# A change to a kernel

A Trainium2 kernel in raw Bass. Each change is traced through the code before it is run; then its result is given, and at the end why.

## The inputs

From the reference program:

~~~python
kernel_name = 'mk_macaron_d1_jaxref_r8_d0baf5'
~~~

The reference program's inputs, by name, type and shape:

~~~text
L0_attn_x: float32 [4, 1024, 128]
L0_attn_w_q12: float32 [128, 256]
L0_attn_w_k12: float32 [128, 256]
L0_attn_w_v: float32 [128, 128]
L0_attn_lambda_q1: float32 [128]
L0_attn_lambda_k1: float32 [128]
L0_attn_lambda_q2: float32 [128]
L0_attn_lambda_k2: float32 [128]
L0_ffn_Wr: float32 [8, 128]
L0_ffn_br: float32 [8]
L0_ffn_W1: float32 [8, 512, 128]
L0_ffn_b1: float32 [8, 512]
L0_ffn_W2: float32 [8, 128, 512]
L0_ffn_b2: float32 [8, 128]
L0_ffn_gamma: float32 [128]
L0_ffn_beta: float32 [128]
~~~

## The kernel

This version passes the check below. Parts that the changes do not touch are left out, as marked.

~~~python
# ... lines 1 to 5 stand in the diff
I32 = mybir.dt.int32
ALU = mybir.AluOpType
ACT = mybir.ActivationFunctionType
AX_X = mybir.AxisListType.X
PE, DVE, ACTE = mybir.EngineType.PE, mybir.EngineType.DVE, mybir.EngineType.Activation
P = 128
class Steps:
    def __init__(self, eng, sem):
        self.eng, self.sem, self.n = eng, sem, 0
    def then(self, ins):
        ins.then_inc(self.sem, 1)
        self.n += 1
        self.eng.wait_ge(self.sem, self.n)
def macaron_kernel(nc, x_in, w_q12, w_k12, w_v, lq1, lk1, lq2, lk2, Wr, br, W1, b1, W2, b2, gamma, beta, out):
    BATCHES, S, D = x_in.shape
    E, F, _ = W1.shape
    TB = S // P
    NT = BATCHES * TB
    N = BATCHES * S
    FC = F // P
    PAIRS = 2 * TB
    GB = BATCHES // 2
    GN = GB * S
    REGION = GN + P
    ROW = D + 1
    GSLOTS = 2 * GN // P + E - 1
# ... lines 32 to 43 left out
    with ctx:
        def sb(name, cols, dt=F32, parts=P):
            return ctx.enter_context(nc.sbuf_tensor(name, [parts, cols], dt))
        def sem(name):
            return ctx.enter_context(nc.semaphore(name))
        banks = ctx.enter_context(nc.psum_tensor("banks", [P, 8 * 512], F32))
# ... lines 50 to 52 left out
        tgt = sb("tgt", NT * D)
# ... lines 54 to 56 left out
        gammab, betab = sb("gammab", D), sb("betab", D)
# ... lines 58 to 80 left out
        GT = GN // P
# ... lines 82 to 89 left out
        sum_r = sb("sum_r", TB * D)
# ... lines 91 to 95 left out
        p1 = [scratch[:, i * S:(i + 1) * S] for i in range(3)]
        p2 = [scratch[:, (3 + i) * S:(4 + i) * S] for i in range(2)]
# ... lines 98 to 111 left out
        cmp1, after, found = zb[:, 0:E * GT], lent(PAIRS * E), lent(PAIRS)
# ... lines 113 to 119 left out
        sums = [sum_r] + [scratch[:, free + i * TB * D:free + (i + 1) * TB * D] for i in range(BATCHES - 1)]
        nb = sb("nb", 2 * TB)
        l1, l2 = sb("l1", TB), sb("l2", TB)
# ... lines 123 to 125 left out
        (router_loaded, router_ready, w_loaded, small_loaded, masks_made, pool_step, dve_step, wT_ps, w1_sb, w2_sb, wr_ps,
         lam_in, lam_ps, lam_exp, ln_stats, ln_rstd, rows_ready, rows_copied, tgtT_ps, tgtT_sb, logits_ps, lg_read,
         gap_ready, gap_exp, cnt_ready, prefix_ps, slots_ready, table_ready, pads_sent,
# ... lines 129 to 135 stand in the diff
            "prefix_ps", "slots_ready", "table_ready", "pads_sent", "xT_ps", "xT_sb",
# ... lines 137 to 143 stand in the diff
        hT_first, w1_first, w1_rest = sem("hT_first"), sem("w1_first"), sem("w1_rest")
        x_loaded = [sem(f"x_loaded{b}") for b in range(BATCHES)]
        xt_loaded = [sem(f"xt_loaded{r}") for r in range(RING)]
        rows_sent = [sem(f"rows_sent{par}") for par in range(2)]
        went_by = sem("went_by")
        z_loaded = [sem(f"z_loaded{h}") for h in range(2)]
        y_sent = [sem(f"y_sent{r}") for r in range(RING)]
        y_written = [sem(f"y_written{r}") for r in range(RING)]
# ... lines 152 to 187 left out
        def expert_offset(eng, s):
            _, values = nc.values_load_multi_w_load_instructions(
                block_at[0:1, s:s + 1], engines=[eng], min_val=0, max_val=(E - 1) * BLOCK,
                skip_runtime_bounds_check_because="VectorE clamps the table to the last expert")
            return values[0]
# ... lines 193 to 195 left out
            r = T % RING
            return (y_written[r], sent(T, r)) if T - RING < SLOTS else (y_sent[r], sent(T, r) - sent(SLOTS, r))
# ... lines 198 to 203 stand in the diff
        MERGING = dict(zip(range(6), [1] * 6)) | {9: 2, 10: 2, 11: 2, 12: 1, 13: 2, 14: 2, 16: 1, 17: 1, 18: 1, 19: 1, 20: 2, 21: 2, 22: 1}
        STATS_AT, TURN_AT = 1, 9
# ... lines 206 to 211 stand in the diff
            eng.sem_inc(went_by, 1)
        block = ctx.enter_context(nc.Block())
        @block.sync
        def _(sp):
# ... lines 216 to 224 left out
            sp.dma_start(gammab[:, :], gamma.partition_broadcast(P)).then_inc(small_loaded, 16)
            sp.dma_start(betab[:, :], beta.partition_broadcast(P)).then_inc(small_loaded, 16)
# ... lines 227 to 233 left out
            def group_ready(p, g):
                sp.wait_ge(table_ready, 2 * p + g + 1)
                sp.wait_ge(pads_sent, 16 * (2 + E * (2 * p + g + 1)))
                for par in range(2):
                    sp.wait_ge(rows_sent[par], 16 * PAIRS * (2 * p + g + 1))
# ... lines 239 to 247 left out
            def write_y(s):
                r = s % RING
                wait_apart(sp, (y_sb, s + 1))
                sp.dma_start(yrows[s // GSLOTS][s % GSLOTS * P:(s % GSLOTS + 1) * P, :], ys[:, r * D:(r + 1) * D]).then_inc(y_written[r], 16)
            def all_sent(g):
                for r in range(RING):
                    sp.wait_ge(y_sent[r], sent(SLOTS + GSLOTS * (g + 1), r) - sent(SLOTS, r))
# ... lines 255 to 273 left out
            sp.wait_ge(dT_ps, TB * BATCHES)
# ... lines 275 to 289 left out
            for b in range(BATCHES):
                sp.wait_ge(x_done, b + 1)
                sp.dma_start(out_v[b], x[:, b * TB * D:(b + 1) * TB * D]).then_inc(stored, 16)
            sp.wait_ge(stored, 16 * BATCHES)
        @block.gpsimd
        def _(pool):
# ... lines 296 to 316 left out
            def rstd(n):
                wait_apart(pool, (ln_stats, n + 1))
                steps.then(pool.tensor_scalar(rs[n % LN], mv[n % LN][:, :, 1], EPS, 0.0, ALU.add, ALU.add))
# ... lines 320 to 329 stand in the diff
                for i in pieces:
                    j, k = i // 2, i % 2
                    pool.indirect_dma_start(rows[b // GB], bass.IndirectOffsetOnAxis(slot_v[:, b, j, k:k + 1], 0),
                                            rows_of(p, b)[:, j, k, :], None).then_inc(rows_sent[b % 2], 16)
            def gather(b, pieces):
                for i in pieces:
                    j, k = i // 2, i % 2
                    if i == 0:
                        wait_apart(pool, (found_rows, b + 1))
                    if i % TB == 0 and b:
                        wait_apart(pool, (z_used, 2 * b + i // TB - 1))
                    pool.indirect_dma_start(zb[:, i * D:(i + 1) * D], None, yrows[b // GB],
                                            bass.IndirectOffsetOnAxis(slot[:, b * PAIRS + i:b * PAIRS + i + 1], 0)).then_inc(z_loaded[i // TB], 16)
            def all_written(g):
                for r in range(RING):
                    wait_apart(pool, (y_written[r], sent(GSLOTS * (g + 1), r)))
# ... lines 346 to 352 left out
            def value_scale(b, g):
                pool.wait_ge(ss_ready, GROUPS * b + g + 1)
                part = slice(g * QG, (g + 1) * QG)
# ... lines 356 to 375 stand in the diff
                scatter(0, b)
            for s in range(SLOTS):
# ... lines 378 to 385 stand in the diff
                    i = s - GATHER_AT
                    gather(i // PAIRS, range(i % PAIRS, i % PAIRS + 1))
                if s in (MERGE_AT + 12, MERGE_AT + 22):
                    rstd(BATCHES + (s - MERGE_AT - 12) // 10)
# ... lines 390 to 439 stand in the diff
            act.dma_start(b1r, b1.rearrange("e (c f) -> (e c) f", f=P)).then_inc(router_loaded, 16)
            act.dma_start(brb[:, :], br.partition_broadcast(P)).then_inc(router_loaded, 16)
# ... lines 442 to 445 left out
            def normalise(dst, src, n, tiles=range(TB)):
                act.wait_ge(ln_rstd, n + 1)
                for j in tiles:
                    ins = act.activation(dst(j), src[:, j * D:(j + 1) * D], ACT.Identity, scale=rs[n % LN][:, j:j + 1], bias=nm[n % LN][:, j:j + 1])
                return ins
            def make_rows(p, b, n, tiles=range(TB)):
                if p:
                    act.wait_ge(rows_sent[b % 2], 16 * PAIRS * (BATCHES // 2 + b // 2))
                ins = normalise(lambda j: rows_of(p, b)[:, j, 0, 0:D], x[:, b * TB * D:(b + 1) * TB * D], n, tiles)
                if tiles[-1] == TB - 1:
                    ins.then_inc(rows_ready, 1)
            def make_xn(b, n, tiles=range(TB)):
                ins = normalise(lambda j: xn[b % 2][:, j * D:(j + 1) * D], x[:, b * TB * D:(b + 1) * TB * D], n, tiles)
                if tiles[-1] == TB - 1:
                    ins.then_inc(xn_ready, 1)
            def copy_rows(p, b):
                act.wait_ge(rows_ready, BATCHES * p + b + 1)
                rb = rows_of(p, b)[:, :, 0, 0:D]
                act.activation(rows_of(p, b)[:, :, 1, 0:D], rb, ACT.Copy)
                act.activation(tgt[:, b * TB * D:(b + 1) * TB * D].rearrange("p (j d) -> p j d", j=TB), rb, ACT.Copy).then_inc(rows_copied, 1)
            def copy_tgtT(a, i):
                act.wait_ge(tgtT_ps, 2 * a + i + 1)
                act.activation(tgtT[:, i * 512:(i + 1) * 512], bank(rows_bank(a)), ACT.Copy).then_inc(tgtT_sb, 1)
            def gap(a):
                act.wait_ge(gap_ready, a + 1)
                act.activation(ex[:, :], ex[:, :], ACT.Exp).then_inc(gap_exp, 1)
# ... lines 472 to 496 left out
            def copy_xnT(b):
                act.wait_ge(xnT_ps, b + 1)
                act.activation(xnTh[:, :], banks[:, 4 * 512:6 * 512], ACT.Copy).then_inc(xnTh_sb, 1)
            def copy_xm(b):
                for m in range(4):
                    act.wait_ge(xm_ps, 4 * b + m + 1)
                    act.activation(xmh[:, m * 512:(m + 1) * 512], bank(m), ACT.Copy).then_inc(xmh_sb, 1)
            def dT_copy(b, i):
                act.wait_ge(dT_ps, TB * b + i + 1)
                if b and i % QG == 0:
                    act.wait_ge(oT_ps, GROUPS * (b - 1) + i // QG + 1)
                act.activation(dT[i // QG].rearrange("p (k q) -> p k q", k=TB)[:, :, (i % QG) * P:(i % QG + 1) * P],
                               banks[:, 4 * 512:6 * 512].rearrange("p (k q) -> p k q", k=TB), ACT.Copy).then_inc(dT_sb, 1)
            def o_copy(b, g):
                act.wait_ge(oT_ps, GROUPS * b + g + 1)
                act.activation(oT[g], bank(6), ACT.Copy).then_inc(oT_sb, 1)
            def squares(b, g):
                act.wait_ge(o_ps, GROUPS * b + g + 1)
                for q in range(QG):
                    i = g * QG + q
                    ins = act.activation(oT[g][:, q * D:(q + 1) * D], bank(o_bank(b, g), q * P, (q + 1) * P), ACT.Square,
# ... lines 518 to 569 stand in the diff
                for j in tiles:
                    c = (f * TB + j) * 2
                    ins = act.activation(sums[f][:, j * D:(j + 1) * D], zs[f][:, 2 * j * D:(2 * j + 1) * D], ACT.Copy, scale=wts[:, c:c + 1])
                if tiles[-1] == TB - 1:
                    ins.then_inc(weighted, 1)
            def rescale(f, tiles):
                ins = normalise(lambda j: sums[f][:, j * D:(j + 1) * D], sums[f], 4 * BATCHES + f, tiles)
                if tiles[-1] == TB - 1:
                    ins.then_inc(scaled, 1)
# ... lines 579 to 586 left out
            for b in range(BATCHES):
# ... lines 588 to 591 left out
                if b == 1:
                    act.wait_ge(lam_ps, 1)
                    act.activation(lame[:, :], bank(5, 0, 2), ACT.Exp).then_inc(lam_exp, 1)
# ... lines 595 to 610 left out
            for s in range(-2, SLOTS):
# ... lines 612 to 623 left out
                for f in range(GB):
# ... lines 625 to 627 left out
                    scale = s - LAST_AT - 18 - 10 * f
# ... lines 629 to 634 left out
        def _(pe):
# ... lines 636 to 658 left out
            def turn_rows(a, i):
                pe.wait_ge(rows_ready, a + 1)
                if i:
                    pe.wait_ge(tgtT_sb, 2 * a + 1)
                elif a:
                    pe.wait_ge(tgtT_sb, 2 * a)
                    if rows_bank(a) == 7:
                        pe.wait_ge(slots_ready, a)
                for j in range(4):
                    ins = pe.transpose(bank(rows_bank(a), j * P, (j + 1) * P), rows_of(*divmod(a, BATCHES))[:, 4 * i + j, 0, 0:D], ident[:, :])
                ins.then_inc(tgtT_ps, 1)
            def logits(a):
                pe.wait_ge(tgtT_sb, 2 * a + 2)
                if a:
                    pe.wait_ge(slots_ready, a)
                lo = bank(7, 0, G).rearrange("p (e t) -> p e t", e=E)
                for j in range(TB):
                    ins = pe.matmul(lo[:, :, j], tgtT[:, j * P:(j + 1) * P], wrT[:, :], start=True, stop=True)
# ... lines 677 to 682 stand in the diff
                r = T % RING
                pe.wait_ge(xt_loaded[r], 16 * (T // RING + 1))
# ... lines 685 to 720 left out
            def multiply_M(b):
                pe.wait_ge(xnTh_sb, b + 1)
                pe.wait_ge(xnTl_sb, b + 1)
                for m in range(4):
                    if b:
                        pe.wait_ge(p_ready, 2 * TB * b - 1 + m // 2)
                    c, h = slice((m // 2) * D, (m // 2 + 1) * D), slice((m % 2) * 512, (m % 2 + 1) * 512)
                    three(bank(m), Mh[:, c], Ml[:, c], xnTh[:, h], xnTl[:, h]).then_inc(xm_ps, 1)
            def scores(b, i):
                for m in range(2):
# ... lines 731 to 736 stand in the diff
            def turn(b, i):
                t = TB * b + i
# ... lines 739 to 744 stand in the diff
            def values(b, g, half):
                if half == 0:
                    pe.wait_ge(dT_sb, TB * b + (g + 1) * QG)
                    if GROUPS * b + g:
                        pe.wait_ge(values_added, GROUPS * b + g)
                for k in range(half * TB // 2, (half + 1) * TB // 2):
                    ins = pe.matmul(bank(6), xn[b % 2][:, k * D:(k + 1) * D], dT[g][:, k * QG * P:(k + 1) * QG * P],
                                    start=(k == 0), stop=(k == TB - 1))
                if half:
                    ins.then_inc(oT_ps, 1)
# ... lines 755 to 760 left out
                ins.then_inc(o_ps, 1)
# ... lines 762 to 796 stand in the diff
            for i in range(2):
                turn_rows(0, i)
            for b in range(BATCHES):
                logits(b)
                prefix(b)
# ... lines 802 to 847 left out
        def _(dve):
# ... lines 849 to 855 left out
            def small_weights():
# ... lines 857 to 860 left out
                dve.tensor_tensor(lamp[:, 1:2], lamv[:, 2:3], lamv[:, 3:4], ALU.mult).then_inc(lam_in, 1)
# ... lines 862 to 869 left out
            def linked(ins):
                ins.then_inc(dve_step, 1)
                steps.n += 1
                wait_apart(dve, (dve_step, steps.n))
# ... lines 874 to 890 left out
            def read_logits(a):
                dve.wait_ge(logits_ps, a + 1)
                dve.tensor_tensor(by_expert(lg), bank(7, 0, G).rearrange("p (e t) -> p e t", e=E), over_tiles(brb), ALU.add).then_inc(lg_read, 1)
            def choose(a):
                dve.wait_ge(lg_read, a + 1)
# ... lines 896 to 906 left out
                dve.tensor_tensor(cnt[:, :], oh1[:, :], oh2[:, :], ALU.add).then_inc(cnt_ready, 1)
                dve.tensor_tensor(ex[:, :], m2[:, :], m1[:, :], ALU.subtract).then_inc(gap_ready, 1)
                yield
            def place(a, b):
                par, p = b % 2, a // BATCHES
                if p:
                    dve.wait_ge(rows_sent[par], 16 * PAIRS * (a // 2))
# ... lines 914 to 936 left out
                dve.tensor_copy(slot[:, b * PAIRS:(b + 1) * PAIRS], sf).then_inc(slots_ready, 1)
                yield
            def at_once(pieces):
                for _ in pieces:
                    pass
# ... lines 942 to 945 left out
            def table(g):
# ... lines 947 to 973 left out
            def find(b):
# ... lines 975 to 984 left out
                dve.wait_ge(rows_sent[b % 2], 16 * PAIRS * (b // GB + 1))
                dve.tensor_tensor(slot[:, b * PAIRS:(b + 1) * PAIRS], found[:, :], mine, ALU.add).then_inc(found_rows, 1)
                yield
            def stage_rest(T, at):
                if T == SLOTS:
                    dve.wait_ge(dT_ps, TB * BATCHES)
# ... lines 991 to 1000 left out
            def add_b2(T, at):
# ... lines 1002 to 1005 left out
                dve.tensor_tensor(ys[:, r * D:(r + 1) * D], y_at(T), blocks[:, B2_AT:][:, bass.ds(at, D)], ALU.add).then_inc(y_sb, 1)
# ... lines 1007 to 1019 left out
            def first_result(b, tiles, z, r):
                for j in tiles:
                    c = (b * TB + j) * D
                    ins = dve.scalar_tensor_tensor(r[:, j * D:(j + 1) * D], z[:, 2 * j * D:(2 * j + 1) * D], w(b, j, 0), tgt[:, c:c + D], ALU.mult, ALU.add)
                return ins
            def second_result(b, tiles, z, r):
                for j in tiles:
# ... lines 1027 to 1032 stand in the diff
                steps.then(first_result(b, tiles, zb, sum_r))
                second_result(b, tiles, zb, sum_r).then_inc(z_used, 1)
                dve.wait_ge(z_used, 2 * b + h + 1)
                return tile_stats(st_r, sum_tile, tiles)
            def center(n, r, tiles=range(TB)):
                dve.wait_ge(ln_stats, n + 1)
                for j in tiles:
# ... lines 1040 to 1048 left out
            def first_merge(n):
                pairs = [range(j, j + 2) for j in range(0, TB, 2)]
                for h in range(2):
# ... lines 1052 to 1056 left out
                    for t in half:
# ... lines 1058 to 1061 left out
                        yield
                    for t in half:
                        ins = tile_stats(st_r, sum_tile, t)
                        if t is pairs[-1]:
                            linked(ins)
                        yield
                batch_stats(st_r, n)
                yield
# ... lines 1070 to 1076 stand in the diff
                for t in pairs:
                    ins = tile_stats(st_x, x_tile(0), t)
                    if t is pairs[-1]:
                        linked(ins)
                    yield
                batch_stats(st_x, n + 1)
                yield
            def last_route(n):
                b, a = BATCHES - 1, 2 * BATCHES - 1
                add_values(b, 1)
                yield
                for t in (range(0, TB // 2), range(TB // 2, TB)):
                    ins = tile_stats(st_x, x_tile(b), t)
                    if t[-1] == TB - 1:
                        linked(ins)
                    yield
                batch_stats(st_x, n)
# ... lines 1094 to 1100 stand in the diff
                dve.wait_ge(ln_stats, n)
                for t in pairs:
                    ins = tile_stats(st_r, lambda j: sums[b][:, j * D:(j + 1) * D], t)
                    if t is pairs[-1]:
                        linked(ins)
                    yield
# ... lines 1107 to 1118 stand in the diff
                dve.wait_ge(xnTh_sb, b + 1)
                dve.tensor_tensor(xnTl[:, :], banks[:, 4 * 512:6 * 512], xnTh[:, :].bitcast(F32), ALU.subtract).then_inc(xnTl_sb, 1)
            def xm_rest(b):
                for m in range(4):
                    h = slice(m * 512, (m + 1) * 512)
                    dve.wait_ge(xmh_sb, 4 * b + m + 1)
                    dve.tensor_tensor(xml[:, h], bank(m), xmh[:, h].bitcast(F32), ALU.subtract).then_inc(xml_sb, 1)
            def add_values(b, g):
                dve.wait_ge(so_ready, GROUPS * b + g + 1)
                for q in range(QG):
                    i = g * QG + q
                    xi = x_tile(b)(i)
                    ins = dve.scalar_tensor_tensor(xi, bank(o_bank(b, g), q * P, (q + 1) * P), so[:, i:i + 1], xi, ALU.mult, ALU.add)
                ins.then_inc(values_added, 1)
                dve.wait_ge(values_added, GROUPS * b + g + 1)
            def attention(b, n):
                def maxima(i):
                    for m in range(2):
                        c = slice(2 * i + m, 2 * i + m + 1)
                        dve.wait_ge(s_ps, 2 * (TB * b + i) + m + 1)
                        dve.tensor_reduce(nb[:, c], banks[:, 2 * m * 512:(2 * m + 2) * 512], AX_X, ALU.max, negate=True).then_inc(nb_ready, 1)
                def difference(i):
                    c = slice(i, i + 1)
                    dve.wait_ge(p_ready, 2 * (TB * b + i) + 2)
                    if i % QG == QG - 1:
                        dve.reciprocal(r1[:, i - QG + 1:i + 1], l1[:, i - QG + 1:i + 1])
                    steps.then(dve.reciprocal(r2[:, c], l2[:, c]))
                    steps.then(dve.tensor_scalar(cc[:, c], l1[:, c], r2[:, c], nlam[:, 0:1], ALU.mult, ALU.mult))
                    pp = p1[(TB * b + i) % 3]
                    dve.scalar_tensor_tensor(pp, p2[i % 2], cc[:, c], pp, ALU.mult, ALU.add).then_inc(diff_ready, 1)
                last, after = b > 0, b < BATCHES - 1
# ... lines 1150 to 1185 stand in the diff
                x_stats(b, b)
            router_weights()
# ... lines 1188 to 1190 left out
            for b in range(BATCHES):
# ... lines 1192 to 1195 left out
                if b == 1:
                    at_once(table(0))
# ... lines 1198 to 1200 left out
            at_once(table(1))
            dve.wait_ge(M_ps, 1)
            steps.then(dve.tensor_scalar(Mh[:, :], bank(3, 0, 2 * D), SCALE, None, ALU.mult))
# ... lines 1204 to 1215 stand in the diff
            xnT_rest(0)
            xm_rest(0)
# ... lines 1218 to 1222 left out
            choosing, placing, tabling = choose(a), place(a, BATCHES - 1), table(1)
            ending = [last_sums(b, n + 1 + b) for b in range(BATCHES)]
            adding = [last_add(b) for b in range(BATCHES)]
            for s in range(-2, SLOTS + 1):
# ... lines 1227 to 1229 left out
                if s == TURN_AT + 3:
                    read_logits(a)
                if CHOOSE_AT <= s < CHOOSE_AT + 3:
                    next(choosing, None)
                    next(choosing, None)
                if CHOOSE_AT + 4 <= s < CHOOSE_AT + 7:
                    next(placing, None)
                    next(placing, None)
# ... lines 1238 to 1254 stand in the diff
        'L0_ffn_b2', 'L0_ffn_gamma', 'L0_ffn_beta']
_OUTS = [((4, 1024, 128), 'float32')]
def kernel(**inputs):
    import numpy as _np
    import concourse.bacc as _bacc
    from concourse import mybir as _mybir
    from concourse.bass_utils import run_bass_kernel_spmd as _run
# ... lines 1262 to 1273 left out
~~~

## The check

Each version is built for the chip and then run in the instruction-level simulator with its race detector on. The run must end, and the outputs must be finite and agree with the reference within bounds. A version can fail by a data race, a semaphore race, a deadlock, NaN or inf, wrong values, a read of memory that it has not written, or a refusal by the build. The simulator fills memory that was never written with NaN and refuses most reads of bytes that still belong to an earlier tile.

## Change 1, to the kernel above

~~~diff
--- before.py
+++ after.py
@@ -1,5 +1,6 @@
 import concourse.bass as bass
 from concourse import mybir
+import itertools
 from contextlib import ExitStack
 F32 = mybir.dt.float32
 F32R = mybir.dt.float32r
@@ -129,7 +130,7 @@
          xT_ps, xT_sb, hT_ps, hT_sb, y_ps, y_sb,
          z_used, xn_ready, xnT_ps, xnTh_sb, xnTl_sb, qkT_ps, qkT_sb, M_ps, M_sb, xm_ps, xmh_sb, xml_sb,
          s_ps, nb_ready, p_ready, diff_ready, dT_ps, dT_sb, oT_ps, oT_sb, o_ps, values_added, beta_added,
-         ss_ready, so_ready, weighted, token_added, scaled, gained, merged, x_done, stored) = (sem(n) for n in (
+         ss_ready, so_ready, weighted, scaled, x_done, stored) = (sem(n) for n in (
             "router_loaded", "router_ready", "w_loaded", "small_loaded", "masks_made", "pool_step", "dve_step", "wT_ps",
             "w1_sb", "w2_sb", "wr_ps", "lam_in", "lam_ps", "lam_exp", "ln_stats", "ln_rstd", "rows_ready",
             "rows_copied", "tgtT_ps", "tgtT_sb", "logits_ps", "lg_read", "gap_ready", "gap_exp", "cnt_ready",
@@ -137,7 +138,7 @@
             "hT_ps", "hT_sb", "y_ps", "y_sb", "z_used", "xn_ready",
             "xnT_ps", "xnTh_sb", "xnTl_sb", "qkT_ps", "qkT_sb", "M_ps", "M_sb", "xm_ps", "xmh_sb", "xml_sb",
             "s_ps", "nb_ready", "p_ready", "diff_ready", "dT_ps", "dT_sb", "oT_ps", "oT_sb", "o_ps",
-            "values_added", "beta_added", "ss_ready", "so_ready", "weighted", "token_added", "scaled", "gained", "merged", "x_done", "stored"))
+            "values_added", "beta_added", "ss_ready", "so_ready", "weighted", "scaled", "x_done", "stored"))
         zs_loaded = [sem(f"zs_loaded{b}") for b in range(BATCHES)]
         counts_ready = sem("counts_ready")
         found_rows = sem("found_rows")
@@ -198,6 +199,7 @@
         N_SMALL = 10
         GROUPS = TB // QG
         Y_BEHIND = 12
+        BETA_AT = 18
         FIND_AT = (8, GSLOTS + 1)
         GATHER_AT = GSLOTS + 1
         MERGE_AT = GATHER_AT + 9
@@ -206,6 +208,10 @@
         CHOOSE_AT = TURN_AT + 4
         PLACED_AT = CHOOSE_AT + 7
         LAST_AT = GSLOTS + 6
+        def halves_of(tiles):
+            return range(tiles * TB // 2, (tiles + 1) * TB // 2)
+        def choose_tile(b):
+            return 0 if b == BATCHES - 1 else 2
         def wait_apart(eng, *waits):
             for sem, v in waits:
                 eng.wait_ge(sem, v)
@@ -320,10 +326,6 @@
                 steps.then(pool.tensor_tensor(rs[n % LN], rs[n % LN], nhalf[:, :], ALU.pow))
                 steps.then(pool.tensor_tensor(nm[n % LN], mv[n % LN][:, :, 0], rs[n % LN], ALU.mult))
                 pool.tensor_scalar(nm[n % LN], nm[n % LN], -1.0, 0.0, ALU.mult, ALU.add).then_inc(ln_rstd, 1)
-            def add_beta(p, b):
-                pool.wait_ge(rows_ready, BATCHES * p + b + 1)
-                xb = x[:, b * TB * D:(b + 1) * TB * D].rearrange("p (j d) -> p j d", j=TB)
-                pool.tensor_tensor(xb, xb, betab[:, :].unsqueeze(1).broadcast_to([P, TB, D]), ALU.add).then_inc(beta_added, 1)
             def scatter(p, b, pieces=range(2 * TB)):
                 if pieces[0] == 0:
                     wait_apart(pool, (slots_ready, BATCHES * p + b + 1), (rows_copied, BATCHES * p + b + 1))
@@ -356,20 +358,6 @@
                 steps.then(pool.tensor_scalar(so[:, part], ss[:, part], OUT_GAIN / D, OUT_GAIN * EPS, ALU.mult, ALU.add))
                 steps.then(pool.tensor_tensor(so[:, part], so[:, part], nhalf[:, 0:QG], ALU.pow))
                 pool.tensor_tensor(so[:, part], so[:, part], r1[:, part], ALU.mult).then_inc(so_ready, 1)
-            def merge_add(b):
-                pool.wait_ge(scaled, b)
-                rb = sum_r[:, :].rearrange("p (j d) -> p j d", j=TB)
-                steps.then(pool.tensor_tensor(rb, rb, gammab[:, :].unsqueeze(1).broadcast_to([P, TB, D]), ALU.mult))
-                pool.wait_ge(beta_added, b + 1)
-                xb = x[:, b * TB * D:(b + 1) * TB * D]
-                pool.tensor_tensor(xb, xb, sum_r[:, :], ALU.add).then_inc(merged, 1)
-            def add_tokens(b):
-                pool.wait_ge(weighted, b + 1)
-                pool.tensor_tensor(sums[b][:, :], sums[b][:, :], tgt[:, b * TB * D:(b + 1) * TB * D], ALU.add).then_inc(token_added, 1)
-            def gain(b):
-                pool.wait_ge(scaled, BATCHES + b)
-                rb = sums[b][:, :].rearrange("p (j d) -> p j d", j=TB)
-                pool.tensor_tensor(rb, rb, gammab[:, :].unsqueeze(1).broadcast_to([P, TB, D]), ALU.mult).then_inc(gained, 1)
             for b in range(BATCHES):
                 rstd(b)
             for b in range(GB):
@@ -378,8 +366,6 @@
                 wait_apart(pool, (y_sb, s + 1))
                 if s < 2 * PAIRS:
                     scatter(0, GB + s // PAIRS, range(s % PAIRS, s % PAIRS + 1))
-                if 2 * PAIRS <= s < 2 * PAIRS + BATCHES:
-                    add_beta(0, s - 2 * PAIRS)
                 if s == GATHER_AT:
                     all_written(0)
                 if GATHER_AT <= s < GATHER_AT + 2 * PAIRS:
@@ -390,50 +376,43 @@
             all_written(1)
             n = BATCHES + 2
             for b in range(BATCHES):
-                if b > 1:
-                    scatter(1, b - 2, range(TB))
-                if b < BATCHES - 1:
+                last, after = b > 0, b < BATCHES - 1
+                if b == BATCHES - 1:
+                    scatter(1, b - 3, range(10, PAIRS))
+                if after:
                     rstd(n)
                     n += 1
-                    merge_add(b + 1)
-                if b:
+                if last:
                     value_scale(b - 1, 1)
-                if b < 2:
-                    gather(b + 2, range(TB))
-                if b > 1:
-                    scatter(1, b - 2, range(TB, 2 * TB))
-                for _ in range((b > 0) + (b < BATCHES - 1)):
+                    rstd(n)
+                    n += 1
+                if after:
+                    if b < 2:
+                        gather(b + 2, range(4))
                     rstd(n)
                     n += 1
                 if b < 2:
-                    gather(b + 2, range(TB, 2 * TB))
+                    gather(b + 2, range(4, PAIRS))
+                if b == 2:
+                    scatter(1, b - 2, range(10))
+                if b == BATCHES - 1:
+                    scatter(1, b - 2)
                 value_scale(b, 0)
-            scatter(1, BATCHES - 2, range(6))
             value_scale(BATCHES - 1, 1)
             assert n == 4 * BATCHES - 1
             for s in range(SLOTS):
                 send(s)
-                if s % 2 and s < 20:
-                    i = 6 + s // 2
-                    scatter(1, BATCHES - 2, range(i, i + 1))
+                if s < PAIRS:
+                    scatter(1, BATCHES - 2, range(s, s + 1))
                 if s == STATS_AT + 3:
                     rstd(n)
                 if PLACED_AT <= s < PLACED_AT + 2 * TB:
                     i = s - PLACED_AT
                     scatter(1, BATCHES - 1, range(i, i + 1))
-                if s in (GSLOTS + 1, GSLOTS + 2, GSLOTS + 3, GSLOTS + 4):
-                    add_beta(1, s - GSLOTS - 1)
-                if s in (LAST_AT + 4, LAST_AT + 8):
-                    add_tokens((s - LAST_AT) // 4 - 1)
                 if s in (LAST_AT + 15, LAST_AT + 25):
                     rstd(4 * BATCHES + (s - LAST_AT - 15) // 10)
-                if s in (LAST_AT + 19, LAST_AT + 29):
-                    gain((s - LAST_AT - 19) // 10)
-            for b in range(GB, BATCHES):
-                add_tokens(b)
             rstd(4 * BATCHES + 2)
             rstd(4 * BATCHES + 3)
-            gain(2)
         @block.scalar
         def _(act):
             act.dma_start(wr[:, :], Wr).then_inc(router_loaded, 16)
@@ -518,52 +497,63 @@
                                          scale=r1[:, i:i + 1], accum_out=ss[:, i:i + 1])
                 ins.then_inc(ss_ready, 1)
             def attention(b, n):
-                def probabilities(i):
+                def probabilities(i, m):
                     t = TB * b + i
-                    for m, (pp, ll) in enumerate(((p1[t % 3], l1), (p2[t % 2], l2))):
-                        act.wait_ge(nb_ready, 2 * t + m + 1)
-                        if m == 0 and t >= 3:
-                            act.wait_ge(dT_ps, t - 2)
-                        if m == 1 and t >= 2:
-                            act.wait_ge(diff_ready, t - 1)
-                        act.activation(pp, banks[:, 2 * m * 512:(2 * m + 2) * 512], ACT.Exp,
-                                       bias=nb[:, 2 * i + m:2 * i + m + 1], scale=1.0,
-                                       accum_out=ll[:, i:i + 1]).then_inc(p_ready, 1)
+                    pp, ll = ((p1[t % 3], l1), (p2[t % 2], l2))[m]
+                    act.wait_ge(nb_ready, 2 * t + m + 1)
+                    if m == 0 and t >= 3:
+                        act.wait_ge(dT_ps, t - 2)
+                    if m == 1 and t >= 2:
+                        act.wait_ge(diff_ready, t - 1)
+                    act.activation(pp, banks[:, 2 * m * 512:(2 * m + 2) * 512], ACT.Exp,
+                                   bias=nb[:, 2 * i + m:2 * i + m + 1], scale=1.0,
+                                   accum_out=ll[:, i:i + 1]).then_inc(p_ready, 1)
                 last, after = b > 0, b < BATCHES - 1
                 a = BATCHES + b - 1
                 for i in range(TB):
                     if b == 0 and i == 0:
                         for r in range(RING):
                             act.wait_ge(y_written[r], sent(SLOTS, r))
-                    probabilities(i)
+                    if last and i == 2:
+                        o_copy(b - 1, 1)
+                    if i == TB - 1:
+                        if last:
+                            copy_tgtT(a, 0)
+                        o_copy(b, 0)
+                        dT_copy(b, i - 2)
+                        if after:
+                            make_xn(b + 1, n + after + last, halves_of(1))
+                    probabilities(i, 0)
+                    if after and i == TB - 1:
+                        copy_xnT(b + 1)
+                    probabilities(i, 1)
                     if last and i == 0:
                         dT_copy(b - 1, TB - 1)
                     if last and i == 2:
-                        o_copy(b - 1, 1)
-                    if after and i == 2:
-                        normalise(lambda j: sum_r[:, j * D:(j + 1) * D], sum_r, n).then_inc(scaled, 1)
-                    if last and i == 3:
                         squares(b - 1, 1)
-                    if i >= 2:
+                    if 2 <= i < TB - 1:
                         dT_copy(b, i - 2)
-                    if last and i == 5:
-                        make_rows(1, b - 1, n + after)
+                    if b > 1 and i == 1:
+                        copy_rows(1, b - 2)
+                    if b > 1 and i == choose_tile(b) + 1:
+                        gap(a - 1)
+                    if after and i in (2, 3):
+                        ins = normalise(lambda j: sum_r[:, j * D:(j + 1) * D], sum_r, n, halves_of(i - 2))
+                        if i == 3:
+                            ins.then_inc(scaled, 1)
+                    if last and i in (4, 5):
+                        make_rows(1, b - 1, n + after, halves_of(i - 4))
                     if after and i == 6:
-                        make_xn(b + 1, n + after + last)
-                    if last and i == 6:
-                        copy_tgtT(a, 0)
+                        make_xn(b + 1, n + after + last, halves_of(0))
+                if after:
+                    copy_xm(b + 1)
+                squares(b, 0)
                 if last:
                     copy_tgtT(a, 1)
-                o_copy(b, 0)
-                if after:
-                    copy_xnT(b + 1)
-                squares(b, 0)
                 dT_copy(b, TB - 2)
-                if after:
-                    copy_xm(b + 1)
-                if last:
+                if b == BATCHES - 1:
+                    copy_rows(1, b - 1)
                     gap(a)
-                    copy_rows(1, b - 1)
                 return n + 2 * after + last
             def weigh(f, tiles):
                 act.wait_ge(zs_loaded[f], 16)
@@ -677,6 +667,7 @@
                 ins.then_inc(logits_ps, 1)
             def prefix(a):
                 pe.wait_ge(cnt_ready, a + 1)
+                pe.wait_ge(lg_read, a + 1)
                 pe.matmul(bank(7, 0, G), upper[:, :], cnt[:, :], start=True, stop=True)
                 pe.matmul(bank(7, G, 2 * G), ones[:, :], cnt[:, :], start=True, stop=True).then_inc(prefix_ps, 1)
             def turn_x(T):
@@ -731,6 +722,9 @@
                     if i:
                         pe.wait_ge(p_ready, 2 * (TB * b + i) + m - 1)
                     for h in range(2):
+                        if i == 0:
+                            pe.wait_ge(xmh_sb, 4 * b + 2 * m + h + 1)
+                            pe.wait_ge(xml_sb, 4 * b + 2 * m + h + 1)
                         c, k = slice(m * S + i * P, m * S + (i + 1) * P), slice(h * 512, (h + 1) * 512)
                         ins = three(bank(2 * m + h), xmh[:, c], xml[:, c], xnTh[:, k], xnTl[:, k])
                     ins.then_inc(s_ps, 1)
@@ -739,6 +733,9 @@
                 pe.wait_ge(diff_ready, t + 1)
                 if t:
                     pe.wait_ge(dT_sb, t)
+                if i == TB - 2 and b < BATCHES - 1:
+                    pe.wait_ge(xnTh_sb, b + 2)
+                    pe.wait_ge(xnTl_sb, b + 2)
                 for k in range(TB):
                     ins = pe.transpose(bank(4 + k // 4, (k % 4) * P, (k % 4 + 1) * P), p1[t % 3][:, k * P:(k + 1) * P], ident[:, :])
                 ins.then_inc(dT_ps, 1)
@@ -762,35 +759,38 @@
             def attention(b):
                 last, after = b > 0, b < BATCHES - 1
                 a = BATCHES + b - 1
-                pe.wait_ge(xmh_sb, 4 * b + 4)
-                pe.wait_ge(xml_sb, 4 * b + 4)
                 for i in range(TB):
+                    if i == TB - 1:
+                        turn(b, i - 2)
                     scores(b, i)
+                    if b > 1 and i == 0:
+                        logits(a - 1)
                     if last and i == 0:
                         turn(b - 1, TB - 1)
-                    if last and i in (1, 2):
-                        values(b - 1, 1, i - 1)
-                    if last and i == 3:
+                    if last and i == 1:
+                        values(b - 1, 1, 0)
+                        values(b - 1, 1, 1)
+                    if last and i == 2:
                         multiply_Wv(b - 1, 1)
-                    if i >= 2:
+                    if b > 1 and i == choose_tile(b) + 1:
+                        prefix(a - 1)
+                    if 2 <= i < TB - 1:
                         turn(b, i - 2)
-                    if last and i in (6, 7):
-                        turn_rows(a, i - 6)
-                    if i in (6, 7):
-                        values(b, 0, i - 6)
-                if last:
-                    logits(a)
+                    if i == 6:
+                        values(b, 0, 0)
+                        values(b, 0, 1)
+                    if last and i == 6:
+                        turn_rows(a, 0)
                 if after:
                     turn_xn(b + 1)
+                if last:
+                    turn_rows(a, 1)
                 multiply_Wv(b, 0)
                 if after:
-                    pe.wait_ge(xnTh_sb, b + 2)
-                    pe.wait_ge(xnTl_sb, b + 2)
+                    multiply_M(b + 1)
                 turn(b, TB - 2)
-                if after:
-                    multiply_M(b + 1)
-                if last:
-                    pe.wait_ge(lg_read, a + 1)
+                if b == BATCHES - 1:
+                    logits(a)
                     prefix(a)
             router_weights()
             pe.wait_ge(router_ready, 1)
@@ -1027,6 +1027,30 @@
                     rj = r[:, j * D:(j + 1) * D]
                     ins = dve.scalar_tensor_tensor(rj, z[:, (2 * j + 1) * D:(2 * j + 2) * D], w(b, j, 1), rj, ALU.mult, ALU.add)
                 return ins
+            def columns(b, piece, pieces):
+                n = TB * D // pieces
+                return slice(b * TB * D + piece * n, b * TB * D + (piece + 1) * n)
+            def add_beta(p, b):
+                dve.wait_ge(rows_ready, BATCHES * p + b + 1)
+                for q in range(2):
+                    xq = x[:, columns(b, q, 2)].rearrange("p (j d) -> p j d", d=D)
+                    ins = dve.tensor_tensor(xq, xq, betab[:, :].unsqueeze(1).broadcast_to([P, TB // 2, D]), ALU.add)
+                    if q:
+                        ins.then_inc(beta_added, 1)
+                    yield
+            def gain(r):
+                for q in range(2):
+                    rq = r[:, columns(0, q, 2)].rearrange("p (j d) -> p j d", d=D)
+                    steps.then(dve.tensor_tensor(rq, rq, gammab[:, :].unsqueeze(1).broadcast_to([P, TB // 2, D]), ALU.mult))
+                    yield
+            def merge_add(b):
+                dve.wait_ge(scaled, b)
+                at_once(gain(sum_r))
+                dve.wait_ge(beta_added, b + 1)
+                for q in range(2):
+                    c = columns(b, q, 2)
+                    ins = dve.tensor_tensor(x[:, c], x[:, c], sum_r[:, columns(0, q, 2)], ALU.add)
+                steps.then(ins)
             def merge_tiles(b, tiles):
                 h = tiles[0] * 2 // TB
                 dve.wait_ge(z_loaded[h], 16 * TB * (b + 1))
@@ -1070,7 +1094,6 @@
                 for t in pairs:
                     center(n, sum_r, t)
                     yield
-                dve.wait_ge(beta_added, 1)
                 for t in pairs:
                     steps.then(add_centered(0, n, sum_r, t))
                     yield
@@ -1094,7 +1117,10 @@
                 yield
             def last_sums(b, n):
                 pairs = [range(j, j + 2) for j in range(0, TB, 2)]
-                dve.wait_ge(token_added, b + 1)
+                dve.wait_ge(weighted, b + 1)
+                for q in range(2):
+                    steps.then(dve.tensor_tensor(sums[b][:, columns(0, q, 2)], sums[b][:, columns(0, q, 2)], tgt[:, columns(b, q, 2)], ALU.add))
+                    yield
                 for t in pairs:
                     steps.then(second_result(b, t, zs[b], sums[b]))
                     yield
@@ -1107,12 +1133,12 @@
                 batch_stats(st_r, n)
                 yield
             def last_add(b):
-                dve.wait_ge(gained, b + 1)
-                dve.wait_ge(beta_added, BATCHES + b + 1)
-                for h in range(2):
-                    c = slice(b * TB * D + h * TB * D // 2, b * TB * D + (h + 1) * TB * D // 2)
-                    ins = dve.tensor_tensor(x[:, c], x[:, c], sums[b][:, h * TB * D // 2:(h + 1) * TB * D // 2], ALU.add)
-                    if h:
+                dve.wait_ge(scaled, BATCHES + b)
+                yield from gain(sums[b])
+                for q in range(2):
+                    c = columns(b, q, 2)
+                    ins = dve.tensor_tensor(x[:, c], x[:, c], sums[b][:, columns(0, q, 2)], ALU.add)
+                    if q:
                         ins.then_inc(x_done, 1)
                     yield
             def xnT_rest(b):
@@ -1150,36 +1176,42 @@
                 a = BATCHES + b - 1
                 for i in range(TB):
                     maxima(i)
+                    if after and i == TB - 1:
+                        xnT_rest(b + 1)
                     if i:
                         difference(i - 1)
+                    if b > 1 and i == 0:
+                        read_logits(a - 1)
+                    if last and i == 0:
+                        add_values(b - 1, 0)
                     if after and i == 0:
-                        merge_tiles(b + 1, range(TB // 2))
+                        merge_tiles(b + 1, halves_of(0))
                     if after and i == 1:
-                        linked(merge_tiles(b + 1, range(TB // 2, TB)))
+                        linked(merge_tiles(b + 1, halves_of(1)))
                         batch_stats(st_r, n)
                         n += 1
-                    if last and i == 4:
+                    if b > 1 and i == choose_tile(b):
+                        at_once(choose(a - 1))
+                    if last and i == 3:
                         add_values(b - 1, 1)
                         x_stats(b - 1, n)
                         n += 1
+                    if b > 1 and i == choose_tile(b) + 2:
+                        at_once(place(a - 1, b - 2))
+                    if b == BATCHES - 1 and i == 4:
+                        at_once(table(0))
                     if after and i == 5:
-                        dve.wait_ge(merged, b + 1)
+                        merge_add(b + 1)
                         x_stats(b + 1, n)
                         n += 1
-                difference(TB - 1)
-                if last:
-                    read_logits(a)
-                if after:
-                    xnT_rest(b + 1)
-                if last:
-                    at_once(choose(a))
                 if after:
                     xm_rest(b + 1)
-                add_values(b, 0)
-                if last:
+                difference(TB - 1)
+                if b == BATCHES - 1:
+                    read_logits(a)
+                    at_once(choose(a))
+                    add_values(b, 0)
                     at_once(place(a, b - 1))
-                if b == GB:
-                    at_once(table(0))
                 return n
             for b in range(2):
                 dve.wait_ge(x_loaded[b], 16)
@@ -1204,12 +1236,15 @@
             dve.scalar_tensor_tensor(Ml[:, :], bank(3, 0, 2 * D), SCALE, Mh[:, :].bitcast(F32), ALU.mult, ALU.subtract).then_inc(M_sb, 1)
             n = BATCHES
             merging = first_merge(n)
+            first_betas, last_betas = (itertools.chain.from_iterable(add_beta(p, b) for b in range(BATCHES)) for p in range(2))
             finding = [find(b) for b in range(BATCHES)]
             for s in range(-2, SLOTS + 1):
                 step(0, s)
                 for g in range(GB):
                     if FIND_AT[g] <= s < FIND_AT[g] + 4 * GB:
                         next(finding[GB * g + (s - FIND_AT[g]) // 4])
+                if BETA_AT <= s < BETA_AT + 2 * BATCHES:
+                    next(first_betas)
                 for _ in range(MERGING.get(s - MERGE_AT, 0)):
                     next(merging, None)
             at_once(merging)
@@ -1238,17 +1273,18 @@
                 if CHOOSE_AT + 7 <= s < CHOOSE_AT + 13:
                     next(tabling, None)
                 for f in range(GB):
-                    if LAST_AT + 7 + 10 * f <= s < LAST_AT + 16 + 10 * f:
+                    if LAST_AT + 5 + 10 * f <= s < LAST_AT + 16 + 10 * f:
                         next(ending[f], None)
-                    if LAST_AT + 22 + 10 * f <= s < LAST_AT + 24 + 10 * f:
+                    if LAST_AT + 20 + 10 * f <= s < LAST_AT + 24 + 10 * f:
                         next(adding[f], None)
+                if GSLOTS - 8 <= s < GSLOTS - 8 + 2 * BATCHES:
+                    next(last_betas)
             for f in range(GB):
                 at_once(adding[f])
             at_once(ending[2])
             at_once(ending[3])
             center(n + BATCHES, sums[BATCHES - 1])
             at_once(adding[2])
-            dve.wait_ge(beta_added, 2 * BATCHES)
             add_centered(BATCHES - 1, n + BATCHES, sums[BATCHES - 1]).then_inc(x_done, 1)
 _INS = ['L0_attn_x', 'L0_attn_w_q12', 'L0_attn_w_k12', 'L0_attn_w_v', 'L0_attn_lambda_q1', 'L0_attn_lambda_k1',
         'L0_attn_lambda_q2', 'L0_attn_lambda_k2', 'L0_ffn_Wr', 'L0_ffn_br', 'L0_ffn_W1', 'L0_ffn_b1', 'L0_ffn_W2',
~~~

### Trace

1. Hunks in diff order.
- `import itertools`.
- `token_added`, `gained` and `merged` leave both the name tuple and the string tuple.
- New `BETA_AT = 18`, `halves_of`, `choose_tile`.
- Pool loses `add_beta`, `merge_add`, `add_tokens` and `gain`. Its attention-phase order of `rstd`, `value_scale`, `gather` and `scatter` changes, and so do the late scatters.
- ACT `attention`: `probabilities` is split by `m`; the copies, `squares`, `gap` and `copy_rows` move.
- PE: `prefix` takes the `lg_read` wait, `scores` the `xmh_sb`/`xml_sb` waits, `turn` the `xnTh_sb`/`xnTl_sb` waits; `logits` and `prefix` move to the next batch; banks 0-7.
- DVE gains the moved arithmetic on `x`, `sum_r` and `sums`. Attention is reordered, and the slot loops get beta, token and gain pieces.

2. Names. Both tuples drop the same three, and no printed user of them remains. `beta_added` stays. `at_once` and `steps` stand earlier in the DVE function. `halves_of(1)` is range(4, 8), whose last tile is `TB - 1`, so `make_xn` and `make_rows` increment once per batch. The new DVE operands are all SBUF fp32, legal there.

3. Are statistics numbered alike on three engines? DVE: merge n, then `x_stats(b - 1)`, then `x_stats(b + 1)`. ACT uses n, `n + after`, `n + after + last`. Pool calls `rstd` 2, 3, 3, 1 times from 6, reaching 15 = `4 * BATCHES - 1`, as asserted. The indices agree.

4. Can Pool's order block DVE? b=0: `rstd(6)`, four gathers for batch 2 (waits `found_rows` 3, `z_used` 3), `rstd(7)`, the remaining gathers (piece 8 waits `z_used` 4), `value_scale(0, 0)`. DVE raises `z_used` to 3 and 4 at i=0 and 1, with no demand on those gathers until b=1. b=1: `value_scale(0, 1)` precedes `gather(3, ...)`, and DVE needs it at i=3. b=2: `scatter(1, 0, range(10))` waits `slots_ready` 5, raised by `place(4, 0)` at DVE i=4, and `rows_copied` 5, raised at ACT i=1. b=3: `scatter(1, 1)` waits `slots_ready` 6, raised at DVE i=2. `make_rows(1, 2)` at i=4 waits `rows_sent[0]` 768; Pool issued the last pieces of `scatter(1, 0)` at its top of b=3. No cycle.

5. Routing shifted by one batch, b=2, a=5. PE i=0 `logits(4)` waits `tgtT_sb` 10, given by `copy_tgtT(4, 1)` at the end of ACT b=1. DVE i=0 reads it, i=2 `choose(4)`; PE i=3 `prefix(4)` waits `cnt_ready` 5 and now `lg_read` 5, so bank 7 is not overwritten under the read. ACT i=3 `gap(4)`; DVE i=4 `place(4, 0)`. `turn_rows(5, 0)` at PE i=6 follows, and where its bank is 7 it waits `slots_ready` 5. For b=3 the same steps fall on tiles 0, 1 and 2. `copy_tgtT` rewrites `tgtT` only after `tgtT_ps`, raised on PE after `logits(a - 1)`; the Trainium skill has matmuls start and complete in program order.

6. Last tile, b=0, i=7, where a deadlock is most plausible. PE `turn(0, 5)` waits `diff_ready` 6 (DVE i=6) and `dT_sb` 5 (ACT i=6), then `scores(0, 7)` waits `p_ready` 13 and 14, then `turn_xn(1)`. ACT: `o_copy(0, 0)` depends on `values(0, 0)` at PE i=6, whose `dT_sb` 4 came at ACT i=5; then `dT_copy(0, 5)`, second half of `make_xn(1)`, `probabilities(7, 0)`, `copy_xnT(1)`, `probabilities(7, 1)`. DVE: `maxima(7)`, `xnT_rest(1)`, `difference(6)`. `probabilities(7, 1)` needs `diff_ready` 6 only. Each wait points backward.

7. After the tile: PE `multiply_Wv(0, 0)`, then `multiply_M(1)` with `p_ready` 15 and 16, both available, then `turn(0, 6)` with `xnTh_sb` 2, `xnTl_sb` 2, `diff_ready` 7, `dT_sb` 6. Banks 4 and 5 thus hold xnT until both readers finish. The waits removed from the end of `attention` reappear in `turn`. For b=1, `turn_rows(4, 1)` waits `tgtT_sb` 9, from the first ACT line of tile 7. The body of `multiply_Wv` and `o_bank` are left out; `values` waiting on `values_added` before bank 6 fits an o that lives there.

8. Are the split `scores` waits enough? At b=1, m=0, h=0 waits 5 on both semaphores: xm slice 0 is copied and subtracted, and columns 0:128 lie in it; bank 0 is free. h=1 waits 6 for bank 1; m=1 reads column 1024 on, slice 2, under 7, and bank 3 under 8. Later tiles follow all four. Closed by those lines.

9. `add_values(b - 1, 0)` now runs at i=0. It waits `so_ready` 2b-1, from `value_scale(b - 1, 0)`, itself after `squares`. `values(b - 1, 1, 0)` at PE i=1 waits `values_added` 2b-1, met there. `difference(3)` rewrites `r1[:, 0:4]` at i=4, after Pool's read.

10. Merge. ACT raises `scaled` to b+1 at i=3; `merge_add(b + 1)` waits that, multiplies by gamma with `steps.then`, waits `beta_added` b+2 and ends on `steps.then(ins)` before `x_stats`. Does dropping `beta_added` waits in `first_merge`, `last_add` and the end leave `x` open? Betas run at s=18..25 and 31..38: four batches of two yields are eight `next` calls each. Later `linked` and `steps.then` waits on DVE follow them before the uses at s>=49 and s=65, and the skill calls the Vector queue strict FIFO. The `rows_ready` wait orders beta after ACT's reads.

11. Is `betab` loaded for DVE, where `add_beta` now reads it? It arrives under `small_loaded`; the DVE wait on that semaphore, if any, lies in omitted lines such as `small_weights`. The shown lines do not settle it; by slot 18 the data is long landed, and a lambda load on the same semaphore would need a full count.

12. Last phase. `last_sums` yields 2+4+4+1 = 11, window `LAST_AT + 5`..`+ 15`; `last_add` yields 4, window `+ 20`..`+ 23`. Pool `rstd` at `+ 15`, ACT rescale starting at `+ 18`, DVE wait at `+ 20`: later than both starts. The rescale's end is in omitted lines; the former Pool gain at `+ 19` suggests it ends in time. `scaled` is 3 after attention, so `BATCHES + b` names the right rescale. `scatter(1, 2)` ends at s=15, before group 1's rows are needed at slot 39.

13. Weighing: the riskiest new accesses are the bank 7 `prefix` write, closed by the `lg_read` wait, and `turn(b, 6)` over xnT, closed by `xnTh_sb` and `xnTl_sb`. What remains open is hidden only: `betab` on DVE, `lent` storage and the rescale's end. The forecast is a pass, with a race as the next likeliest end.

Verdict before the run: it passes the check (chance of passing: 77 in 100).

### Result

The version deadlocked.

~~~text
DeadlockException: Deadlock detected!
simulate(): machine quiescent with 22 timeline(s) still parked — deadlock:
  Core 0: ACT waits for PE, PE waits for DVE, DVE waits for ACT.
  Core 0: ACT is stuck at I-5595 (EventSemaphore, just before kernel.py:465): hT_ps (Sem131) is 42 and must be >= 43. PE I-11047 (Matmult, kernel.py:684) would add 1, but comes 1 instruction after I-11046, where PE is stuck; 269 more instructions would add to it.
  Core 0: PE is stuck at I-11046 (Matmult, kernel.py:684): w1_rest (Sem172) is 21 and must be >= 22. DVE I-19263 (TensorCopy, kernel.py:993) would add 1, but comes 6 instructions after I-19249, where DVE is stuck; 134 more instructions would add to it.
  Core 0: DVE is stuck at I-19249 (TensorTensor, kernel.py:1037): rows_ready (Sem116) is 4 and must be >= 5. ACT I-7365 (Activation, kernel.py:428) would add 1, but comes 689 instructions after I-5595, where ACT is stuck; 3 more instructions would add to it.
  Core 0: PL is stuck at I-3698 (EventSemaphore, just before kernel.py:334): y_sb (Sem134) is 18 and must b
~~~

## Trying a fix

DVE is the link out of place: at I-19249 it needs `rows_ready` 5 and has 4. ACT's I-7365 would add the fifth, 689 instructions past I-5595, where ACT waits for PE; PE needs `w1_rest` 22, from I-19263, six instructions past DVE's stop. Pool's line is cut; its `y_sb` is 18.

In `add_beta`, 5 is `BATCHES * p + b + 1` for p=1, b=0; the first slot loop needs p=0, hence 1. The added `first_betas, last_betas` line causes this. Its inner generators read the outer `p` only at `next`; unpacking has by then exhausted the outer generator and left `p` at 1 for both. Each chain must bind its own phase. Two separate chains with literal 0 and 1 supply that, leaving `add_beta` and its wait intact.

~~~diff
--- before.py
+++ after.py
@@ -1237,5 +1237,6 @@
             n = BATCHES
             merging = first_merge(n)
-            first_betas, last_betas = (itertools.chain.from_iterable(add_beta(p, b) for b in range(BATCHES)) for p in range(2))
+            first_betas = itertools.chain.from_iterable(add_beta(0, b) for b in range(BATCHES))
+            last_betas = itertools.chain.from_iterable(add_beta(1, b) for b in range(BATCHES))
             finding = [find(b) for b in range(BATCHES)]
             for s in range(-2, SLOTS + 1):
~~~

The first chain now waits for `rows_ready` 1 to 4, and the message shows 4 already reached; the second waits for 5 to 8 in the later loop. Each still yields eight times, so `next` cannot run out, and `beta_added` keeps its count of eight. What the deadlock hid remains: the reordered attention, the shared `small_loaded` wait for `betab` and the end of the rescale. A pass is likelier than a second fault. Chance of passing: 84 in 100.

The patched version passed the check.

The pass confirms the late binding of `p` and shows that no second deadlock was hidden behind it; the patched version was not run on a chip. The patch cures the fault. It adds no wait, keeps both beta runs on DVE and gives up no part of the change. No other printed line builds nested lazy generators in this way.

## Why change 1 failed

The deciding rule is Python's and is visible in the code: a generator expression evaluates only its outermost iterable at once, and every other name in it is looked up when an item is drawn. Before the change Pool called `add_beta(0, s - 2 * PAIRS)` and `add_beta(1, s - GSLOTS - 1)` directly, with the phase as a literal.

The wrong wait is in the program itself, so a chip would hang too (not run); the Trainium skill's page on debugging hangs lists unsatisfiable semaphore waits as a cause.

The trace in hindsight. Step 10 went wrong. It says "Betas run at s=18..25 and 31..38: four batches of two yields are eight `next` calls each" and takes the `rows_ready` wait only as what "orders beta after ACT's reads", without working out its value. It counted the calls but assumed that `first_betas` carries `p` = 0. The line that builds the two chains was never quoted or expanded; step 1 passes over it as well.

Expanding that line and putting its `p` into the wait at s=18 was enough. The raise that the wait then asks for comes from `make_rows(1, b - 1, ...)` inside the ACT `attention`, after the first slot loop that DVE has yet to feed.

Step 13 then left only hidden places open and ranked a race as the next likeliest end. Steps 4 and 6 looked for cycles inside the attention phase only, whereas the cycle lies in the first slot loop.

To carry over. Where a change emits instructions from lazy Python generators, work out the value each captured variable has when `next` runs, and put that value into the semaphore waits and operands that it sets, at the slot where they are issued.
